# A change to a kernel

A Trainium2 kernel in raw Bass. Each change is traced through the code before it is run; then its result is given, and at the end why.

## The inputs

The reference program's inputs, by name, type and shape:

~~~text
x: float32 [64, 32, 256]
ctx_1024: float32 [64, 257, 256]
mask_BxS2_bf1: bool [64, 257]
L0_xattn_ln_x_g: float32 [256]
L0_xattn_ln_x_b: float32 [256]
L0_xattn_ln_l_g: float32 [256]
L0_xattn_ln_l_b: float32 [256]
L0_xattn_qn_g: float32 [64]
L0_xattn_kn_g: float32 [64]
L0_xattn_Wq: float32 [256, 1024]
L0_xattn_Wkv: float32 [256, 2048]
L0_xattn_Wout: float32 [1024, 256]
L0_xattn_bout: float32 [256]
L0_attn_Wq: float32 [256, 256]
L0_attn_Wk: float32 [256, 256]
L0_attn_Wv: float32 [256, 256]
L0_attn_Wo: float32 [256, 256]
L0_attn_qn_w: float32 [16]
L0_attn_kn_w: float32 [16]
L0_ffn_gate_w: float32 [256, 64]
L0_ffn_shared_gate_w: float32 [256, 1]
L0_ffn_shared_gate_up_w: float32 [256, 1024]
L0_ffn_shared_down_w: float32 [512, 256]
L0_ffn_expert_gate_up_w: float32 [64, 256, 256]
L0_ffn_expert_down_w: float32 [64, 128, 256]
L1_xattn_wq: float32 [256, 16, 64]
L1_xattn_wk: float32 [256, 16, 64]
L1_xattn_wv: float32 [256, 16, 64]
L1_xattn_wo: float32 [16, 64, 256]
L1_xattn_bo: float32 [256]
L1_attn_c_attn_w: float32 [768, 256]
L1_attn_c_attn_b: float32 [768]
L1_attn_q2l_w: float32 [32, 16]
L1_attn_q2l_b: float32 [32]
L1_attn_kv2l_w: float32 [32, 16]
L1_attn_kv2l_b: float32 [32]
L1_attn_l2o_w: float32 [16, 32]
L1_attn_l2o_b: float32 [16]
L1_attn_wqk_w: float32 [32, 32]
L1_attn_wqk_b: float32 [32]
L1_attn_cproj_w: float32 [256, 256]
L1_attn_cproj_b: float32 [256]
L1_ffn_weight: float32 [256, 256]
L1_ffn_aux_weight1: float32 [256, 256]
L1_ffn_aux_weight2: float32 [256, 256]
L1_ffn_bias: float32 [256]
~~~

## The kernel

This version passes the check below. Parts that the changes do not touch are left out, as marked.

~~~python
from collections import namedtuple
from contextlib import ExitStack, contextmanager
import numpy as np
import concourse.bass as bass
from concourse import mybir
F32 = mybir.dt.float32
BF16 = mybir.dt.bfloat16
U32 = mybir.dt.uint32
F32R = mybir.dt.float32r
U8 = mybir.dt.uint8
ALU = mybir.AluOpType
ACT = mybir.ActivationFunctionType
AX = mybir.AxisListType
P = 128
B, S, D = 64, 32, 256
NT = B * S // P
BT = P // S
FC = D // P
H, DH = 16, 64
INNER = H * DH
# ... lines 21 to 28 left out
LN_EPS = 1e-5
# ... lines 30 to 36 left out
class Kit:
    def __init__(self, nc, ctx, dram):
# ... lines 39 to 41 left out
        self.X = ctx.enter_context(nc.sbuf_tensor("residual", [P, NT, D], F32))
        self.ident = ctx.enter_context(nc.sbuf_tensor("ident", [P, P], F32))
        self.ident16 = ctx.enter_context(nc.sbuf_tensor("ident16", [P, P], BF16))
        self.neg_half = ctx.enter_context(nc.sbuf_tensor("neg_half", [P, 2 * H], F32))
# ... lines 46 to 67 left out
    def sems(self, stage, names):
        return named({n: self.semaphore(f"{stage}_{n}") for n in names.split()})
# ... lines 70 to 73 left out
def hold(engine, sem, value, passed):
    engine.wait_ge(sem, value)
    engine.sem_inc(passed, 1)
def row_stats(nc, dve, rows, stats, mean_var, stats_done, aggr_done, base=0):
# ... lines 78 to 82 left out
def inv_root(nc, pool, neg_half, out, value, scale, shift, op, done_scaled, n_scaled, done):
    nc.gpsimd.tensor_scalar(out, value, scale, shift, ALU.mult, op).then_inc(done_scaled, 1)
    pool.wait_ge(done_scaled, n_scaled)
    nc.gpsimd.tensor_tensor(out, out, neg_half, ALU.pow).then_inc(done, 1)
class Norm:
    def __init__(self, kit, stage, stack):
        self.kit, self.nc = kit, kit.nc
# ... lines 90 to 103 left out
    def ready(self, dve, count=1):
        dve.wait_ge(self.s.rstd, count)
    def rows(self, out, n, rstd=None):
        rstd = self.m.rstd[:, bass.ds(n, 1)] if rstd is None else rstd
# ... lines 108 to 128 left out
        self.kit, self.weights = kit, weights
# ... lines 130 to 151 left out
def keyed_vector(front, dve):
    kit, nc, m, s, wk = front.kit, front.kit.nc, front.m, front.s, front.weights.mk
    RB, KEYS, ROWS, NK = front.RB, front.KEYS, front.ROWS, front.NK
    rows_bank, norm_bank, key_bank, raw_in = front.rows_bank, front.norm_bank, front.key_bank, front.raw_in
    def norm_stats(n, k, loads):
        if isinstance(n, int):
            past(dve, s.aggr, n * KF)
        dve.wait_ge(raw_in[k], loads * 16)
        for c in range(KF):
            nc.vector.bn_stats(m.stats[:, c, :], m.raw[:, k, c, :]).then_inc(s.stats, 1)
        hold(dve, s.stats, (n + 1) * KF, s.passed_dve)
        for c in range(KF):
            nc.vector.bn_aggr(m.mv[:, k, c, :], m.stats[:, c, :]).then_inc(s.aggr, 1)
    def norm_rows(n, k, b):
        dve.wait_ge(s.rstd, n + 1)
        if not isinstance(n, int) or n >= RB:
            dve.wait_ge(s.rT_ps, n + (1 - RB))
            dve.wait_ge(s.r_lo, n + (1 - RB))
        for c in range(KF):
            nc.vector.scalar_tensor_tensor(m.rows[:, b, c, :], m.raw[:, k, c, :], m.mv[:, k, c, 0:1], wk.g_x[:],
                                           ALU.subtract, ALU.mult).then_inc(s.cent, 1)
        dve.wait_ge(s.cent, (n + 1) * KF)
        for c in range(KF):
            nc.vector.scalar_tensor_tensor(m.rows[:, b, c, :], m.rows[:, b, c, :], m.rstd[:, k, c:c + 1], wk.b_x[:],
                                           ALU.mult, ALU.add).then_inc(s.rows, 1)
# ... lines 177 to 190 left out
    return named(dict(norm_stats=norm_stats, norm_rows=norm_rows, rows_low=rows_low, keys=keys, key_sums=key_sums))
def keyed_pool(front, pool):
    kit, nc, m, s, wk = front.kit, front.kit.nc, front.m, front.s, front.weights.mk
    RB, KEYS, ROWS, NK = front.RB, front.KEYS, front.ROWS, front.NK
    rows_bank, norm_bank, key_bank, raw_in = front.rows_bank, front.norm_bank, front.key_bank, front.raw_in
    def rstd(n, k):
        hold(pool, s.aggr, (n + 1) * KF, s.passed_pool)
        inv_root(nc, pool, kit.neg_half[:, 0:KF], m.rstd[:, k, :], m.mv[:, k, :, 1], 1.0, LN_EPS, ALU.add, s.eps, n + 1, s.rstd)
# ... lines 199 to 209 left out
    return named(dict(rstd=rstd, key_norms=key_norms, last_key=last_key))
def keyed_scalar(front, act):
    kit, nc, m, s, wk = front.kit, front.kit.nc, front.m, front.s, front.weights.mk
# ... lines 213 to 237 left out
def keyed_tensor(front, pe):
    kit, nc, m, s, wk = front.kit, front.kit.nc, front.m, front.s, front.weights.mk
# ... lines 240 to 283 left out
    def norms_T(n):
        pe.wait_ge(s.rk3, n * 4 + 4)
        pe.wait_ge(s.sums, n + 1)
        for t in range(KF):
            mm = nc.tensor.matmul(norm_bank[:, t * P:(t + 1) * P], m.rk3[:, t, :], kit.ident16[:], start=True, stop=True)
        mm.then_inc(s.rkT_ps, 1)
    def spread(n):
        pe.wait_ge(s.rkT, n + 1)
        for e in range(2):
            for i in range(2):
                rows = slice(DH * i, DH * i + S)
# ... lines 295 to 298 left out
def latent_queries(kit, cross, front, ahead):
    nc, d = kit.nc, kit.dram
    X = kit.X
    XP = 4
# ... lines 303 to 309 stand in the diff
            g_l=([P, D], F32), b_l=([P, D], F32), g_x=([B, D], F32), b_x=([B, D], F32), gain=([P, 4], F32),
            wq=([P, FC, INNER], F32), wk=([P, FC, INNER], F32), cent=([P, 2, D], F32), ln=([P, 2, D], F32), hi=([P, 2, D], F32R), lo=([P, 2, D], F32R),
            lnT=([P, 2, FC, P], F32), ksq=([P, INNER], F32), qsq=([P, INNER], F32), q=([P, 2, INNER], F32), key=([P, 2, INNER], F32),
            ssk=([P, 2, H], F32), ssq=([P, 2, H], F32), rq=([P, 2, H], F32), rk=([P, 2, H], F32),
            qT=([P, 2, BT, NP_, S], F32), kT=([P, 2, BT, NP_, S], F32), last=([B, D], F32), mvl=([B, 1, 2], F32), rl=([B, 1], F32),
# ... lines 315 to 321 stand in the diff
        ln_stored, qT_stored, kT_stored = kit.pair("lat", "ln_stored"), kit.pair("lat", "qT_stored"), kit.pair("lat", "kT_stored")
        def past(engine, sem, value):
            if not isinstance(value, int) or value > 0:
                engine.wait_ge(sem, value)
        with nc.Block(no_gpsimd_drain=True) as block:
            @block.sync
            def _(sp):
                x_tiles = d.x.rearrange("(t p) d -> p t d", p=P)
                def rows(i):
                    part = slice(i * NT // XP, (i + 1) * NT // XP)
# ... lines 332 to 339 stand in the diff
                        sp.dma_start(m.gain[half * DH:(half + 1) * DH, i:i + 1], g.unsqueeze(1)).then_inc(s.w_in, 16)
                rows(1)
                sp.dma_start(m.wk[:], d.Wkv[:, 0:INNER].rearrange("(f p) n -> p f n", p=P)).then_inc(s.wk_in, 16)
                for i in range(2, XP):
                    rows(i)
                sp.dma_start(m.last[:], d.ctx[:, CTX - 1, :]).then_inc(s.last_in, 16)
                for sb, src in ((m.g_x, d.ln_x_g), (m.b_x, d.ln_x_b)):
                    sp.dma_start(sb[:], src.partition_broadcast(B)).then_inc(s.last_in, 16)
# ... lines 348 to 350 left out
                sp.dma_start(m.valid[:], d.mask).then_inc(s.valid_in, 16)
                for u in range(NT // 2):
                    for k in range(2):
                        n = u * 2 + k
                        sp.wait_ge(s.hi, n + 1)
                        sp.dma_start(d.lat_hi[n], m.hi[:, k, :].bitcast(F32)).then_inc(ln_stored[k], 16)
                        sp.wait_ge(s.lo, n + 1)
                        sp.dma_start(d.lat_lo[n], m.lo[:, k, :].bitcast(F32)).then_inc(ln_stored[k], 16)
# ... lines 359 to 361 left out
                        sp.wait_ge(s.kT, (n + 1) * 2)
                        sp.dma_start(d.kT0[:, bass.ts(n, BT)], m.kT[:, k]).then_inc(kT_stored[k], 16)
                sp.wait_ge(s.last_hi, 2)
                sp.wait_ge(s.last3, 1)
                sp.dma_start(d.last_parts, m.last3[:].bitcast(F32)).then_inc(s.last_out, 16)
# ... lines 367 to 374 left out
                sp.wait_ge(fs.set, 4)
# ... lines 376 to 380 left out
            def _(dve):
                f = keyed_vector(front, dve)
                nc.vector.memset(kit.neg_half[:], -0.5).then_inc(s.half, 1)
                nc.vector.memset(m.mask[:], 0.0).then_inc(s.set, 1)
                def moments(tiles):
                    for t in tiles:
                        dve.wait_ge(x_in[t * XP // NT], 16)
                        nc.vector.bn_stats(m.stats[:, t, :], X[:, t, :]).then_inc(s.stats, 1)
                    for t in tiles:
                        dve.wait_ge(s.stats, t + 1)
                        nc.vector.bn_aggr(m.mv[:, t, :], m.stats[:, t, :]).then_inc(s.aggr, 1)
                def variances(tiles, count):
                    part = slice(tiles.start, tiles.stop)
                    dve.wait_ge(s.r1, count)
                    nc.vector.tensor_tensor(m.var2[:, part], m.r1[:, part], m.r1[:, part], ALU.mult).then_inc(s.r1sq, 1)
                    dve.wait_ge(s.r1sq, count)
                    nc.vector.tensor_tensor(m.var2[:, part], m.var2[:, part], m.mv[:, part, 1], ALU.mult).then_inc(s.var2, 1)
                def roots(tiles, count):
                    part = slice(tiles.start, tiles.stop)
                    dve.wait_ge(s.r2, count)
                    nc.vector.tensor_tensor(m.r[:, part], m.r1[:, part], m.r2[:, part], ALU.mult).then_inc(s.r, 1)
# ... lines 402 to 412 stand in the diff
                    dve.sem_inc(kT_stored[k], 16)
                def normed(n, k):
                    nc.vector.scalar_tensor_tensor(m.cent[:, k, :], X[:, n, :], m.mv[:, n, 0:1], m.g_l[:], ALU.subtract, ALU.mult).then_inc(s.cent, 1)
                    dve.wait_ge(s.cent, n + 1)
                    if not isinstance(n, int) or n >= 2:
                        dve.wait_ge(s.lnT_ps, n + (-1))
                        dve.wait_ge(s.lo, n + (-1))
                    nc.vector.scalar_tensor_tensor(m.ln[:, k, :], m.cent[:, k, :], m.r[:, bass.ds(n, 1)], m.b_l[:], ALU.mult, ALU.add).then_inc(s.ln_ready, 1)
# ... lines 421 to 429 stand in the diff
                def queries(n, k):
                    dve.wait_ge(s.rq, n + 1)
                    dve.wait_ge(s.q_copied, n + 1)
                    scaled(m.q[:, k, :], m.rq[:, k, :], s.qh)
                def keys(n, k):
                    dve.wait_ge(s.rk, n + 1)
                    dve.wait_ge(s.k_copied, n + 1)
                    scaled(m.key[:, k, :], m.rk[:, k, :], s.kh)
                def queries_T(n, k, stores):
                    dve.wait_ge(qT_stored[k], stores * 16)
                    dve.wait_ge(s.qT_ps, n * 2 + 1)
                    nc.vector.tensor_scalar(m.qT[:, k, :, 0:HP, :], kit.psum(6).rearrange("p (a b t) -> p b a t", a=HP, b=BT), m.gain[:, 2:3], None, ALU.mult).then_inc(s.qT_low, 1)
                def biased(n):
                    return nc.vector.tensor_tensor(X[:, n, :], X[:, n, :], cross.m.bo[:], ALU.add)
                def step(n):
                    k = n % 2
                    query_sums(n + 1, 1 - k)
                    keys(n, k)
# ... lines 448 to 502 stand in the diff
                queries_T(n, 0, u + 1)
                f.norm_stats(2, 0, 2)
                f.rows_low(0, 0)
                key_sums(n + 1, 1)
                queries(n + 1, 1)
                for t in range(n - 2, n + 2):
                    added = biased(t)
# ... lines 510 to 513 left out
                f.norm_stats(3, 1, 2)
# ... lines 515 to 528 left out
            def _(pool):
                f = keyed_pool(front, pool)
                nc.gpsimd.memset(fm.one[:], 1.0).then_inc(fs.set, 1)
                nc.gpsimd.memset(fm.tails[:].bitcast(F32), 0.0).then_inc(fs.set, 1)
                nc.gpsimd.memset(fm.rk3[:], 0.0).then_inc(fs.set, 1)
                nc.gpsimd.memset(fm.rkb[:], 1.0).then_inc(fs.set, 1)
                def first_roots(tiles, calls):
                    part = slice(tiles.start, tiles.stop)
                    hold(pool, s.aggr, tiles.stop, s.passed)
                    inv_root(nc, pool, kit.neg_half[:, 0:len(tiles)], m.r1[:, part], m.mv[:, part, 1], 1.0, LN_EPS, ALU.add, s.eps, calls + 1, s.r1)
                def second_roots(tiles, calls, count):
                    part = slice(tiles.start, tiles.stop)
                    hold(pool, s.var2, count, s.passed)
                    inv_root(nc, pool, kit.neg_half[:, 0:len(tiles)], m.r2[:, part], m.var2[:, part], 1.0, LN_EPS, ALU.add, s.eps, calls + 1, s.r2)
                pool.wait_ge(s.half, 1)
# ... lines 544 to 553 stand in the diff
                def step(n):
                    inverse_norms(n + 1, 1 - n % 2)
                    low(n + 2, n % 2, n // 2 + 2)
# ... lines 557 to 585 stand in the diff
                f.last_key(0, 0)
                f.last_key(1, 1)
                f.rstd(2, 0)
                f.rstd(3, 1)
                f.key_norms(0)
            @block.scalar
            def _(act):
                f = keyed_scalar(front, act)
                def rows_T(n, k):
                    act.wait_ge(s.lnT_ps, n + 1)
                    nc.scalar.copy(m.lnT[:, k].rearrange("p f t -> p (f t)"), kit.psum(0)[:, 0:FC * P]).then_inc(s.lnT, 1)
                def high(n, k, stores):
                    act.wait_ge(s.ln_ready, n + 1)
                    act.wait_ge(ln_stored[k], stores * 32)
                    nc.scalar.copy(m.hi[:, k, :], m.ln[:, k, :]).then_inc(s.hi, 1)
# ... lines 601 to 607 left out
                def key_squares(n, k):
                    act.wait_ge(s.k_ps, n + 1)
                    past(act, s.kss, n)
                    nc.scalar.activation(m.ksq[:], kit.bank[1][:].rearrange("p a t -> p (a t)"), ACT.Square).then_inc(s.k_sq, 1)
                    if not isinstance(n, int) or n >= 2:
                        act.wait_ge(s.kT_ps, n * 2 + (-2))
                    nc.scalar.copy(m.key[:, k, :], kit.bank[1][:].rearrange("p a t -> p (a t)")).then_inc(s.k_copied, 1)
                def queries_T(n, k, stores):
                    act.wait_ge(qT_stored[k], stores * 16)
                    act.wait_ge(s.qT_ps, n * 2 + 2)
                    nc.scalar.activation(m.qT[:, k, :, HP:NP_, :], kit.psum(7).rearrange("p (a b t) -> p b a t", a=HP, b=BT), ACT.Identity, scale=m.gain[:, 2:3]).then_inc(s.qT_high, 1)
                def keys_T(n, k, stores):
                    act.wait_ge(kT_stored[k], stores * 16)
                    for i, bank in enumerate((1, 6)):
                        act.wait_ge(s.kT_ps, n * 2 + (i + 1))
                        nc.scalar.copy(m.kT[:, k, :, i * HP:(i + 1) * HP, :], kit.psum(bank).rearrange("p (a b t) -> p b a t", a=HP, b=BT)).then_inc(s.kT, 1)
                def last_rows():
                    act.wait_ge(s.lastn, 1)
                    for i in range(2):
                        nc.scalar.copy(m.last3[:, i, :], m.lastn[:]).then_inc(s.last_hi, 1)
                    act.wait_ge(s.lastT_ps, 1)
                    nc.scalar.copy(m.lastT[:], kit.psum(0)[:, 0:FC * B].rearrange("p (f t) -> p f t", f=FC)).then_inc(s.lastT, 1)
                def last_squares():
                    act.wait_ge(s.kl_ps, 1)
                    act.wait_ge(s.split, 2)
                    nc.scalar.activation(m.high[0:B, 0, :], kit.bank[2][0:B].rearrange("p a t -> p (a t)"), ACT.Square).then_inc(s.kl_sq, 1)
                    nc.scalar.copy(m.high[0:B, 1, :], kit.bank[2][0:B].rearrange("p a t -> p (a t)")).then_inc(s.kl_copied, 1)
                high(0, 0, 1)
                rows_T(0, 0)
                ahead(act)
                high(1, 1, 1)
                rows_T(1, 1)
                query_squares(0, 0)
                key_squares(0, 0)
                def step(n):
                    k, u = n % 2, n // 2
                    query_squares(n + 1, 1 - k)
# ... lines 645 to 655 stand in the diff
                act.wait_ge(fs.cent, 2 * KF)
                front.raw(act, 2, 0)
                front.raw(act, 3, 1)
                query_squares(NT - 1, 1)
                key_squares(NT - 1, 1)
# ... lines 661 to 671 left out
                act.wait_ge(fs.cent, 3 * KF)
# ... lines 673 to 676 left out
                f.key_sums(1)
                f.norms_T(0)
                act.wait_ge(fs.set, 4)
                f.spread(0)
# ... lines 681 to 688 stand in the diff
                    for f in range(FC):
                        mm = nc.tensor.transpose(kit.psum(0)[:, f * P:(f + 1) * P], m.ln[:, k, f * P:(f + 1) * P], kit.ident[:])
                    mm.then_inc(s.lnT_ps, 1)
                def product(lhsT, rows, bank, w, done):
                    for half in range(2):
                        for f in range(FC):
                            mm = nc.tensor.matmul(kit.psum(bank + half)[0:rows, :], lhsT[:, f, :], w[:, f, half * 512:(half + 1) * 512], start=(f == 0), stop=(f == FC - 1))
                    mm.then_inc(done, 1)
                def queries(n, k):
                    pe.wait_ge(s.lnT, n + 1)
                    past(pe, s.q_copied, n)
                    product(m.lnT[:, k], P, 4, m.wq, s.q_ps)
                def keys(n, k):
                    past(pe, s.k_copied, n)
                    product(m.lnT[:, k], P, 2, m.wk, s.k_ps)
                def columns(rows, bank, size, done):
                    for a in range(HP):
                        mm = nc.tensor.transpose(kit.psum(bank)[:, a * size:(a + 1) * size], rows[:, a * P:(a + 1) * P], kit.ident[0:size, 0:size])
                    mm.then_inc(done, 1)
                def queries_T(n, k):
                    pe.wait_ge(s.qh, n + 1)
                    past(pe, s.kT, n * 2)
# ... lines 711 to 713 left out
                def keys_T(n, k):
                    pe.wait_ge(s.kh, n + 1)
                    columns(m.key[:, k, 0:HP * P], 1, P, s.kT_ps)
                    pe.wait_ge(s.qT_low, n + 1)
# ... lines 718 to 755 stand in the diff
                for n in range(NT - 2):
                    step(n)
                queries(NT - 1, 1)
# ... lines 759 to 764 stand in the diff
                keys_T(NT - 2, 0)
                pe.wait_ge(s.k_copied, NT)
                f.keys(0, 0, 0, early_banks)
                f.keys(0, 0, 1, early_banks)
# ... lines 769 to 775 left out
                pe.wait_ge(s.kT, NT * 2)
# ... lines 777 to 785 left out
                pe.wait_ge(fs.kT, 2 * front.KEYS)
                f.spread(0)
class CrossWeights:
    def __init__(self, kit, stack, stage, keyed):
        self.kit, self.keyed = kit, keyed
        self.m = kit.buffers(stack, wv=([P, FC, INNER], F32), wo=([P, NP_, D], F32), bo=([P, D], F32))
        if keyed:
            self.mk = kit.buffers(stack, wk_hi=([P, FC, INNER], F32R), wk_lo=([P, FC, INNER], F32R), sel=([P, 2, P], BF16),
                                  g_x=([P, D], F32), b_x=([P, D], F32), heads=([P, 2, S], F32))
            self.loaded, self.count = kit.semaphore(f"{stage}_loaded"), 16 * 6
        else:
            self.mp = kit.buffers(stack, wkT=([P, NP_, D], F32))
            self.first, self.first_count = kit.semaphore(f"{stage}_first"), 16 * 2
            self.loaded, self.count = kit.semaphore(f"{stage}_loaded"), 16 * 2
# ... lines 800 to 814 left out
def cross_keyed(kit, stage, weights, front, plain, after):
    nc, d = kit.nc, kit.dram
    X, wm, wk = kit.X, weights.m, weights.mk
# ... lines 818 to 1111 left out
def cross_plain(kit, stage, kept, weights, plain, norm, turning, after):
    nc, d = kit.nc, kit.dram
    X, wm, wkT = kit.X, weights.m, weights.mp.wkT
# ... lines 1115 to 1117 left out
    with kit.memory() as st:
# ... lines 1119 to 1149 left out
        with nc.Block(no_gpsimd_drain=True) as block:
# ... lines 1151 to 1169 left out
            def _(dve):
# ... lines 1171 to 1216 left out
                def step(g, j, n, inside, more):
                    if inside:
                        maxima(n + 1, 0)
                        if more and j == 6:
                            queries_T(turn(g + 1), 2, ALL)
                        probs_low(n)
                        softmax(n + 1)
                        if g == 0 and j in (0, 3):
                            total(GN + j // 3)
                        if g == 0 and j in (1, 3):
                            added(GN + j // 3)
                        if more and j == 4:
                            normed_rows(g + 1, turn(g + 1), ALL)
                    elif more:
                        queries_T(turn(g + 1), 4, ALL)
                        queries(g + 1)
                        probs_low(n)
                        maxima(n + 1, 0)
                        softmax(n + 1)
                    else:
                        probs_low(n)
                def last(g):
# ... lines 1239 to 1307 left out
                def step(g, j, n, inside, more):
                    if n + 2 < B:
                        differences(n + 2)
                    if more and j == 4:
                        inverse(g + 1, turn(g + 1), ALL)
                    if more and j == 5:
                        bias(g + 1)
                    if g > 0 and j == 1:
                        after.root(pool, (g - 1) * GN, GN, g - 1)
                    ahead(g, j)
                    if n + 2 < B:
                        parts(n + 2)
# ... lines 1320 to 1336 left out
            def _(act):
# ... lines 1338 to 1365 left out
                def step(g, j, n, inside, more):
                    if inside:
                        if more and j == 5:
                            rows_T(turn(g + 1), ALL)
                        if more and j == 6:
                            queries_T(turn(g + 1), 1, ALL)
                        probs_high(n)
                        exps(n + 1, 0)
                        exps(n + 1, 1)
                        mixed(n, j)
                    elif more:
                        queries_T(turn(g + 1), 3, ALL)
                        queries(g + 1)
                        probs_high(n)
                        exps(n + 1, 0)
                        mixed(n, j)
                        exps(n + 1, 1)
                    else:
                        probs_high(n)
                        mixed(n, j)
                def last(g):
# ... lines 1387 to 1500 left out
                def step(g, j, n, inside, more):
                    if inside:
                        scores(n + 1, 0)
                        if more and j == 5:
                            rows_T(g + 1, ALL, n)
                        if more and j == 6:
                            queries_T(turn(g + 1), 1, ALL, n)
                            queries_T(turn(g + 1), 2, ALL, n)
                        probs_T(n)
                        scores(n + 1, 1)
                        if j == 0:
                            past(pe, s.x_add, g * GN)
                        if more and j == 5:
                            pe.wait_ge(s.xlT, turn(g + 1) + 1)
                        if more and j == 6:
                            pe.wait_ge(s.q_act, turn(g + 1) * 2 + 1)
                            pe.wait_ge(s.q_dve, turn(g + 1) * 2 + 1)
                        mix(n)
                    elif more:
                        queries_T(turn(g + 1), 3, ALL, n)
                        queries_T(turn(g + 1), 4, ALL, n)
                        queries(g + 1)
                        probs_T(n)
                        scores(n + 1, 0)
                        mix(n)
                        scores(n + 1, 1)
                    else:
                        probs_T(n)
                        mix(n)
# ... lines 1530 to 1543 left out
class PlainWeights:
    rotary = False
    def __init__(self, kit, stack, later, queries_in):
        self.kit, self.flat = kit, kit.buffers(later, flat=([P, FC * 4 * D], F32)).flat
        gain = kit.buffers(stack, gain=([P, 2], F32)).gain
# ... lines 1549 to 1551 left out
        self.zeroed, self.loaded, self.count = kit.semaphore("plain_zeroed"), kit.semaphore("plain_loaded"), 16 * (4 + 2 * BT)
# ... lines 1553 to 1564 left out
class RotaryWeights:
    rotary = True
    def __init__(self, kit, stack):
        self.kit = kit
# ... lines 1569 to 1571 left out
        self.zeroed, self.loaded, self.count = kit.semaphore("rotary_zeroed"), kit.semaphore("rotary_loaded"), 16 * (5 + 8)
# ... lines 1573 to 1577 left out
        for src, dst in ((d.cprojT.rearrange("(f p) n -> p f n", p=P), m.wo[:]), (d.cprojb.partition_broadcast(P), m.bo[:]),
                         (d.cos, m.cos[:]), (d.sin, m.sin[:]), (d.causal, m.causal[:])):
# ... lines 1580 to 1584 left out
class RotaryProducts:
    def __init__(self, kit, stack, weights):
        self.kit, self.out = kit, weights
# ... lines 1588 to 1591 left out
        self.count = 16 * 11
# ... lines 1593 to 1595 left out
        for src, dst in ((d.kvb.unsqueeze(1), m.kvb[:]), (d.kv2l.unsqueeze(1).to_broadcast([32, 8, 16]), m.kvr[:]), (d.l2oT.unsqueeze(1).to_broadcast([32, 8, 16]), m.lor[:]),
                         (d.blk, m.blk[:]), (d.cw.rearrange("(c p) n -> p c n", p=P), m.cw[:])):
            engine.dma_start(dst, src).then_inc(s.loaded, 16)
        for i, src in enumerate((d.q2lT, d.kv2lT)):
            engine.dma_start(m.rep[:, i], src.unsqueeze(0).to_broadcast([8, 16, 32])).then_inc(s.loaded, 16)
        for src, dst in ((d.cb, m.cb[:]), (d.q2lb.partition_broadcast(P), m.qlb[:]), (d.kvb.partition_broadcast(P), m.klb[:]), (d.l2ob.partition_broadcast(P), m.lob[:])):
            engine.dma_start(dst, src).then_inc(s.loaded, 16)
    def take(self, dve):
        nc, kit, m, s, w = self.kit.nc, self.kit, self.m, self.s, self.out.m.w
# ... lines 1605 to 1616 left out
        nc, kit, s, w = self.kit.nc, self.kit, self.s, self.out.m.w
# ... lines 1618 to 1622 left out
        nc, kit, m, s = self.kit.nc, self.kit, self.m, self.s
# ... lines 1624 to 1630 left out
    def high(self, act):
# ... lines 1632 to 1653 left out
        nc, kit, m, s = self.kit.nc, self.kit, self.m, self.s
# ... lines 1655 to 1676 left out
def self_attention(kit, stage, weights, norm, ahead, extra, after):
    nc = kit.nc
    X = kit.X
    rotary, wm = weights.rotary, weights.m
    LS = S ** -0.5
    EV = D // H
# ... lines 1683 to 1685 left out
    with kit.stage() as st:
# ... lines 1687 to 1689 left out
        if rotary:
            r = kit.buffers(st, one=([P, P], BF16), causal=([P, HC, S], BF16),
                            lat=([P, 2 * H, S], F32), turn=([P, 2 * H, S], F32), qrT=([P, 512], F32), qb=([P, 1], F32))
# ... lines 1693 to 1709 left out
        with nc.Block(no_gpsimd_drain=True) as block:
# ... lines 1711 to 1769 left out
                def step(n, has):
                    if n == -4:
                        constants()
                    if has(1):
                        shifted(n + 1)
                    if has(-1):
                        add(n - 1)
                    if has(1):
                        softmax(n + 1)
                    if has(6):
                        if n + 6 == NT - GN:
                            norm.ready(dve, NG)
                        rows(n + 6)
                    if has(3):
                        queries_keys(n + 3)
                    if has(4):
                        if rotary:
                            cosines(n + 4)
                        else:
                            key_sums(n + 4)
                    if n == -2:
                        for t in range(NT - GN, NT):
                            norm.tile(dve, t)
# ... lines 1793 to 1801 left out
            def _(pool):
                def inner(n):
                    if rotary:
                        pool.wait_ge(s.lat, n * 2 + 2)
                        past(pool, s.qk, n)
                        lat, turn = (x[:].rearrange("p h (i e) -> p h i e", e=2) for x in (r.lat, r.turn))
# ... lines 1808 to 1816 left out
                def step(n, has):
                    if rotary and has(2):
                        bias(n + 2)
                    if has(4):
                        inner(n + 4)
                    if n == 0:
                        norm.root(pool, NT - GN, GN, NG - 1)
                    if has(-2) and n % GN == 1:
                        after.root(pool, n - 3, GN, (n - 3) // GN)
# ... lines 1826 to 1837 left out
            def _(act):
# ... lines 1839 to 1856 left out
                def values(n):
# ... lines 1858 to 1861 left out
                    src = kit.psum(1)[:, D:2 * D].rearrange("p (a i e) -> p a i e", i=2, e=EV)
# ... lines 1863 to 1892 left out
                def step(n, has):
                    if has(2):
                        queries_T(n + 2)
                    if has(1):
                        exps(n + 1)
                    if has(2):
                        keys_T(n + 2)
                    if has(5):
                        rows_T(n + 5)
                    if has(0):
                        mix_T(n)
                    if rotary and has(2):
                        latent_T(n + 2)
                    if has(4):
                        values(n + 4)
                        inner(n + 4)
                    if extra is not None and n == -4:
                        extra.first_copy(act)
                    if extra is not None and n == -3:
                        extra.second_copy(act)
# ... lines 1913 to 1995 left out
                def step(n, has):
                    if has(1):
                        scores(n + 1)
                    if has(2):
                        queries_keys_T(n + 2, has(3))
                    if has(5):
                        rows_T(n + 5)
                    if has(-1):
                        output(n - 1)
                    if has(0):
                        mix(n, has(1))
                    if rotary and has(2):
                        latent_T(n + 2)
                    if has(4):
                        values(n + 4)
                        project(n + 4)
                    if extra is not None and n == -4:
                        extra.first_product(pe)
                    if extra is not None and n == -3:
                        extra.second_product(pe)
# ... lines 2016 to 2019 left out
class MapWeights:
    def __init__(self, kit, stack):
        self.kit = kit
        self.m = kit.buffers(stack, wT=([P, FC, D], F32), a1T=([P, FC, D], F32), a2=([P, FC, D], F32), b=([P, D], F32), a12=([P, FC, D], F32), w=([P, FC, D], F32))
        self.loaded, self.count = kit.semaphore("map_loaded"), 64
# ... lines 2025 to 2028 left out
        for sb, src in ((m.wT, d.weightT), (m.a1T, d.aux1T), (m.a2, d.aux2)):
# ... lines 2030 to 2048 left out
def tanh_map(kit, weights, norm):
    nc, d = kit.nc, kit.dram
    X = kit.X
# ... lines 2052 to 2129 left out
class MixtureWeights:
    def __init__(self, kit, stack):
        self.kit = kit
        self.m = kit.buffers(stack, wg=([P, FC, E_ + 1], F32), sgu=([P, FC, 2 * IS], F32), sd=([P, IS // P, D], F32), before=([P, P], F32),
                             rank=([P, NT], F32), first=([P, E_], F32), anti=([P, P], F32))
        self.loaded, self.count = kit.semaphore("moe_loaded"), 112
    def load(self, engine):
        m, d = self.m, self.kit.dram
        for sb, src in ((m.wg, d.gates_w), (m.sgu, d.shared_gu), (m.sd, d.shared_down)):
            engine.dma_start(sb[:], src.rearrange("(f p) n -> p f n", p=P)).then_inc(self.loaded, 16)
        for sb, src in ((m.before, d.before), (m.rank, d.rank), (m.first, d.first), (m.anti, d.anti)):
            engine.dma_start(sb[:], src).then_inc(self.loaded, 16)
class ExpertWeights:
    def __init__(self, kit, stack):
        self.kit = kit
        m = kit.buffers(stack, wgu=([P, E_ // 2, FC, 2 * I_], F32), wd=([I_, E_ // 2, D], F32))
        self.wgu, self.wd = m
        self.loaded, self.count = kit.semaphore("experts_early"), 2 * 16 * (E_ // 2)
# ... lines 2148 to 2153 left out
        self.kit = kit
# ... lines 2155 to 2166 left out
def route(kit, weights, norm, kept, early, routed):
    nc, d = kit.nc, kit.dram
    X = kit.X
# ... lines 2170 to 2612 left out
def build(nc, dram):
    d = dram
    with ExitStack() as ctx:
        kit = Kit(nc, ctx, dram)
        with kit.stage() as outer:
# ... lines 2618 to 2620 left out
            with kit.stage() as st:
                plain = PlainWeights(kit, st, outer, queries_in)
                with kit.stage() as inner:
                    kit.last_kT = inner.enter_context(nc.sbuf_tensor("last_kT", [P, NP_, B], F32))
                    cross = CrossWeights(kit, inner, "xa0", True)
# ... lines 2626 to 2631 left out
            with kit.stage() as st:
                turning = RotaryWeights(kit, st)
                with kit.stage() as inner:
                    cross = CrossWeights(kit, inner, "xa1", False)
                    cross_plain(kit, "xa1", kept, cross, plain, norms.lq1, turning, norms.sa1)
                last = MapWeights(kit, st)
                self_attention(kit, "sa1", turning, norms.sa1, last.load, last, norms.map)
                tanh_map(kit, last, norms.map)
def kernel(**inputs):
# ... lines 2641 to 2676 left out
    for i in ("hi", "lo"):
        lat = nc.dram_tensor(f"scratch_lat_{i}", (B * S, D), F32, kind="Internal").ap()
# ... lines 2679 to 2691 left out
~~~

## The check

Each version is built for the chip and then run in the instruction-level simulator with its race detector on. The run must end, and the outputs must be finite and agree with the reference within bounds. A version can fail by a data race, a semaphore race, a deadlock, NaN or inf, wrong values, a read of memory that it has not written, or a refusal by the build. The simulator fills memory that was never written with NaN and refuses most reads of bytes that still belong to an earlier tile.

## Change 1, to the kernel above

~~~diff
--- before.py
+++ after.py
@@ -303,7 +303,8 @@
     HP = NP_ // 2
     fm, fs = front.m, front.s
     early_banks = [kit.psum(2), kit.psum(3)]
-    FIRST, REST = range(NT // XP), range(NT // XP, NT)
+    FIRST, MIDDLE, LAST = range(NT // XP), range(NT // XP, NT // 2), range(NT // 2, NT)
+    LATER = 4
     with kit.stage() as st:
         m = kit.buffers(
             st, stats=([P, NT + 1, 6], F32), mv=([P, NT, 2], F32), r1=([P, NT], F32), var2=([P, NT], F32), r2=([P, NT], F32), r=([P, NT], F32),
@@ -315,7 +316,7 @@
             lastn=([B, D], F32), lastT=([P, FC, B], F32), ssl=([B, H], F32), rkl=([B, H], F32), last3=([B, 3, D], F32R),
             valid=([B, CTX], U8), mask=([B, KF * P + S + LEFT], BF16), sel=([P, 2, P], F32))
         m = named({**m._asdict(), "high": fm.kT[:, 0].rearrange("p a r -> p (a r)")[:, 0:FC * INNER].rearrange("p (f n) -> p f n", f=FC)})
-        s = kit.sems("lat", "w_in wk_in last_in valid_in half set ident16 stats aggr eps r1 r1sq var2 r2 r gain cent ln_ready hi lo lnT_ps lnT k_ps k_sq k_copied kss "
+        s = kit.sems("lat", "norm_in w_in wk_in last_in valid_in half set ident16 stats aggr eps r1 r1sq var2 r2 r gain cent ln_ready hi lo lnT_ps lnT k_ps k_sq k_copied kss "
                      "q_ps q_sq q_copied qss rq_scaled rq rk_scaled rk qh kh qT_ps qT_low qT_high kT_ps kT last_cent passed lastn last_hi last3 lastT_ps lastT kl_ps kl_sq "
                      "kl_copied kl_ss rkl_scaled rkl klh klT_ps klT masked mask_out last_out sel_in high split")
         x_in = kit.several("lat", "x_in", XP)
@@ -332,8 +333,8 @@
                     sp.dma_start(X[:, part, :], x_tiles[:, part, :]).then_inc(x_in[i], 16)
                 rows(0)
                 for sb, src in ((m.g_l, d.ln_l_g), (m.b_l, d.ln_l_b)):
-                    sp.dma_start(sb[:], src.partition_broadcast(P)).then_inc(s.w_in, 16)
-                sp.dma_start(kit.ident[:], d.ident).then_inc(s.w_in, 16)
+                    sp.dma_start(sb[:], src.partition_broadcast(P)).then_inc(s.norm_in, 16)
+                sp.dma_start(kit.ident[:], d.ident).then_inc(s.norm_in, 16)
                 sp.dma_start(m.wq[:], d.Wq.rearrange("(f p) n -> p f n", p=P)).then_inc(s.w_in, 16)
                 for half in range(2):
                     for i, g in enumerate((d.qn_g, d.kn_g)):
@@ -402,11 +403,8 @@
                     dve.wait_ge(s.r, count)
                 moments(FIRST)
                 variances(FIRST, 1)
-                dve.wait_ge(s.w_in, 128)
-                nc.vector.tensor_copy(kit.ident16[:], kit.ident[:]).then_inc(s.ident16, 1)
-                nc.vector.scalar_tensor_tensor(m.gain[:, 2:3], m.gain[:, 0:1], DH ** -0.5, m.gain[:, 1:2], ALU.mult, ALU.mult).then_inc(s.gain, 1)
                 roots(FIRST, 1)
-                dve.wait_ge(s.gain, 1)
+                dve.wait_ge(s.norm_in, 48)
                 for k in range(2):
                     dve.sem_inc(ln_stored[k], 32)
                     dve.sem_inc(qT_stored[k], 16)
@@ -421,9 +419,13 @@
                 def query_sums(n, k):
                     dve.wait_ge(s.q_sq, n + 1)
                     nc.vector.tensor_reduce(m.ssq[:, k, :], m.qsq[:].rearrange("p (h e) -> p h e", h=H), AX.X, ALU.add).then_inc(s.qss, 1)
+                    dve.wait_ge(s.qss, n + 1)
+                    nc.vector.tensor_scalar(m.rq[:, k, :], m.ssq[:, k, :], 1.0 / DH, 1e-16, ALU.mult, ALU.max).then_inc(s.rq_scaled, 1)
                 def key_sums(n, k):
                     dve.wait_ge(s.k_sq, n + 1)
                     nc.vector.tensor_reduce(m.ssk[:, k, :], m.ksq[:].rearrange("p (h e) -> p h e", h=H), AX.X, ALU.add).then_inc(s.kss, 1)
+                    dve.wait_ge(s.kss, n + 1)
+                    nc.vector.tensor_scalar(m.rk[:, k, :], m.ssk[:, k, :], 1.0 / DH, 1e-16, ALU.mult, ALU.max).then_inc(s.rk_scaled, 1)
                 def scaled(rows, inverse, done):
                     nc.vector.tensor_tensor(rows.rearrange("p (h e) -> p h e", h=H), rows.rearrange("p (h e) -> p h e", h=H),
                                             inverse.unsqueeze(2).to_broadcast([rows.shape[0], H, DH]), ALU.mult).then_inc(done, 1)
@@ -448,55 +450,68 @@
                     queries_T(n, k, n // 2 + 1)
                     key_sums(n + 1, 1 - k)
                     if n == 1:
-                        roots(REST, 2)
+                        roots(MIDDLE, 2)
+                    if n == 5:
+                        roots(LAST, 3)
                     if n + 3 < NT:
                         normed(n + 3, 1 - k)
                     queries(n + 1, 1 - k)
-                    if n >= 2:
-                        biased(n - 2)
+                    if 6 <= n < 12:
+                        biased(2 * n - 12)
+                        biased(2 * n - 11)
                 normed(0, 0)
                 normed(1, 1)
-                moments(REST)
+                dve.wait_ge(s.w_in, 80)
+                nc.vector.tensor_copy(kit.ident16[:], kit.ident[:]).then_inc(s.ident16, 1)
+                nc.vector.scalar_tensor_tensor(m.gain[:, 2:3], m.gain[:, 0:1], DH ** -0.5, m.gain[:, 1:2], ALU.mult, ALU.mult).then_inc(s.gain, 1)
+                moments(MIDDLE)
                 normed(2, 0)
                 query_sums(0, 0)
                 key_sums(0, 0)
+                dve.wait_ge(s.gain, 1)
                 queries(0, 0)
                 step(0)
-                variances(REST, 2)
+                variances(MIDDLE, 2)
+                step(1)
+                moments(LAST)
+                f.norm_stats(0, 0, 1)
+                step(2)
+                variances(LAST, 3)
                 dve.wait_ge(s.last_in, 48)
                 row_stats(nc, dve, [m.last[:]], m.stats[0:B, NT:NT + 1, :], m.mvl, s.stats, s.aggr, NT)
-                f.norm_stats(0, 0, 1)
-                step(1)
+                step(3)
                 f.norm_stats(1, 1, 1)
+                step(4)
+                step(5)
                 dve.wait_ge(s.wk_in, 16)
                 nc.vector.tensor_scalar(m.high.bitcast(U32), m.wk[:].bitcast(U32), HIGH, None, ALU.bitwise_and).then_inc(s.high, 1)
+                step(6)
+                dve.wait_ge(cross.loaded, cross.count)
                 dve.wait_ge(s.high, 1)
                 nc.vector.tensor_copy(cross.mk.wk_hi[:], m.high).then_inc(s.split, 1)
-                dve.wait_ge(cross.loaded, cross.count)
-                step(2)
+                nc.vector.scalar_tensor_tensor(m.lastn[:], m.last[:], m.mvl[:, 0, 0:1], m.g_x[:], ALU.subtract, ALU.mult).then_inc(s.last_cent, 1)
+                dve.wait_ge(s.last_cent, 1)
+                dve.wait_ge(s.r2, 4)
+                nc.vector.scalar_tensor_tensor(m.lastn[:], m.lastn[:], m.rl[:, 0:1], m.b_x[:], ALU.mult, ALU.add).then_inc(s.lastn, 1)
+                step(7)
                 nc.vector.tensor_tensor(cross.mk.wk_lo[:], m.wk[:], m.high, ALU.subtract).then_inc(s.split, 1)
+                step(8)
+                dve.wait_ge(s.kl_sq, 1)
+                nc.vector.tensor_reduce(m.ssl[:], m.high[0:B, 0, :].rearrange("p (h e) -> p h e", h=H), AX.X, ALU.add).then_inc(s.kl_ss, 1)
                 dve.wait_ge(s.sel_in, 16)
                 nc.vector.tensor_copy(cross.mk.sel[:], m.sel[:]).then_inc(s.split, 1)
-                nc.vector.scalar_tensor_tensor(m.lastn[:], m.last[:], m.mvl[:, 0, 0:1], m.g_x[:], ALU.subtract, ALU.mult).then_inc(s.last_cent, 1)
-                dve.wait_ge(s.last_cent, 1)
-                dve.wait_ge(s.r2, 3)
-                nc.vector.scalar_tensor_tensor(m.lastn[:], m.lastn[:], m.rl[:, 0:1], m.b_x[:], ALU.mult, ALU.add).then_inc(s.lastn, 1)
-                step(3)
-                f.norm_rows(0, 0, 0)
-                step(4)
-                dve.wait_ge(s.kl_sq, 1)
-                nc.vector.tensor_reduce(m.ssl[:], m.high[0:B, 0, :].rearrange("p (h e) -> p h e", h=H), AX.X, ALU.add).then_inc(s.kl_ss, 1)
-                step(5)
+                step(9)
                 dve.wait_ge(s.rkl, 1)
                 dve.wait_ge(s.kl_copied, 1)
                 scaled(m.high[0:B, 1, :], m.rkl[:], s.klh)
-                step(6)
+                step(10)
                 dve.wait_ge(s.klT_ps, 1)
                 nc.vector.tensor_copy(kit.last_kT[:].rearrange("p a b -> p (a b)"), kit.psum(1)).then_inc(s.klT, 1)
-                step(7)
+                f.norm_rows(0, 0, 0)
+                step(11)
                 f.norm_rows(1, 1, 1)
-                for n in range(8, NT - 2):
-                    step(n)
+                step(12)
+                step(13)
                 n, u = NT - 2, NT // 2 - 1
                 keys(n, 0)
                 query_sums(n + 1, 1)
@@ -544,10 +559,10 @@
                 first_roots(FIRST, 0)
                 second_roots(FIRST, 1, 1)
                 def inverse_norms(n, k):
-                    hold(pool, s.qss, n + 1, s.passed)
-                    inv_root(nc, pool, kit.neg_half[:, 0:H], m.rq[:, k, :], m.ssq[:, k, :], 1.0 / DH, 1e-16, ALU.max, s.rq_scaled, n + 1, s.rq)
-                    hold(pool, s.kss, n + 1, s.passed)
-                    inv_root(nc, pool, kit.neg_half[:, 0:H], m.rk[:, k, :], m.ssk[:, k, :], 1.0 / DH, 1e-16, ALU.max, s.rk_scaled, n + 1, s.rk)
+                    pool.wait_ge(s.rq_scaled, n + 1)
+                    nc.gpsimd.tensor_tensor(m.rq[:, k, :], m.rq[:, k, :], kit.neg_half[:, 0:H], ALU.pow).then_inc(s.rq, 1)
+                    pool.wait_ge(s.rk_scaled, n + 1)
+                    nc.gpsimd.tensor_tensor(m.rk[:, k, :], m.rk[:, k, :], kit.neg_half[:, 0:H], ALU.pow).then_inc(s.rk, 1)
                 def low(n, k, stores):
                     hold(pool, s.hi, n + 1, s.passed)
                     nc.gpsimd.tensor_tensor(m.lo[:, k, :], m.ln[:, k, :], m.hi[:, k, :].bitcast(F32), ALU.subtract).then_inc(s.lo, 1)
@@ -557,29 +572,34 @@
                 low(0, 0, 1)
                 low(1, 1, 1)
                 inverse_norms(0, 0)
-                first_roots(REST, 2)
+                first_roots(MIDDLE, 2)
                 inverse_norms(1, 1)
-                second_roots(REST, 3, 2)
+                second_roots(MIDDLE, 3, 2)
                 low(2, 0, 2)
                 step(1)
+                first_roots(LAST, 4)
+                step(2)
+                second_roots(LAST, 5, 3)
+                f.rstd(0, 0)
+                step(3)
                 hold(pool, s.aggr, NT + 1, s.passed)
-                inv_root(nc, pool, kit.neg_half[0:B, 0:1], m.rl[:], m.mvl[:, :, 1], 1.0, LN_EPS, ALU.add, s.eps, 5, s.r2)
-                f.rstd(0, 0)
-                step(2)
+                inv_root(nc, pool, kit.neg_half[0:B, 0:1], m.rl[:], m.mvl[:, :, 1], 1.0, LN_EPS, ALU.add, s.eps, 7, s.r2)
+                step(4)
                 f.rstd(1, 1)
-                step(3)
-                step(4)
-                hold(pool, s.kl_ss, 1, s.passed)
-                inv_root(nc, pool, kit.neg_half[0:B, 0:H], m.rkl[:], m.ssl[:], 1.0 / DH, 1e-16, ALU.max, s.rkl_scaled, 1, s.rkl)
                 step(5)
-                hold(pool, s.last_hi, 1, s.passed)
-                nc.gpsimd.tensor_tensor(m.last3[:, 2, :], m.lastn[:], m.last3[:, 0, :].bitcast(F32), ALU.subtract).then_inc(s.last3, 1)
-                step(6)
                 pool.wait_ge(s.set, 1)
                 hold(pool, s.valid_in, 16, s.passed)
                 for at, rows in ((0, slice(0, KF * P)), (KF * P + S, slice(KF * P, CTX))):
                     nc.gpsimd.tensor_scalar(m.mask[:, at:at + rows.stop - rows.start], m.valid[:, rows], 1.0, MASKED, ALU.subtract, ALU.mult).then_inc(s.masked, 1)
-                for n in range(7, NT - 2):
+                step(6)
+                step(7)
+                step(8)
+                hold(pool, s.kl_ss, 1, s.passed)
+                inv_root(nc, pool, kit.neg_half[0:B, 0:H], m.rkl[:], m.ssl[:], 1.0 / DH, 1e-16, ALU.max, s.rkl_scaled, 1, s.rkl)
+                step(9)
+                hold(pool, s.last_hi, 1, s.passed)
+                nc.gpsimd.tensor_tensor(m.last3[:, 2, :], m.lastn[:], m.last3[:, 0, :].bitcast(F32), ALU.subtract).then_inc(s.last3, 1)
+                for n in range(10, NT - 2):
                     step(n)
                 inverse_norms(NT - 1, 1)
                 hold(pool, s.klT, 1, s.passed)
@@ -645,11 +665,11 @@
                     high(n + 2, k, u + 2)
                     rows_T(n + 2, k)
                     key_squares(n + 1, 1 - k)
-                    if n == 4:
+                    if n == 4 + LATER:
                         last_squares()
                     queries_T(n, k, u + 1)
                     keys_T(n, k, u + 1)
-                    if n == 3:
+                    if n == 3 + LATER:
                         last_rows()
                 for n in range(NT - 2):
                     step(n)
@@ -681,8 +701,7 @@
             @block.tensor
             def _(pe):
                 f = keyed_tensor(front, pe)
-                pe.wait_ge(s.w_in, 128)
-                pe.wait_ge(s.ident16, 1)
+                pe.wait_ge(s.norm_in, 48)
                 def rows_T(n, k):
                     pe.wait_ge(s.ln_ready, n + 1)
                     past(pe, s.lnT, n)
@@ -718,38 +737,39 @@
                     columns(m.key[:, k, HP * P:INNER], 6, P, s.kT_ps)
                 def last_rows_T():
                     pe.wait_ge(s.lastn, 1)
-                    pe.wait_ge(s.lnT, 6)
+                    pe.wait_ge(s.lnT, 6 + LATER)
                     for part in range(FC):
                         mm = nc.tensor.transpose(kit.psum(0)[:, part * B:(part + 1) * B], m.lastn[:, part * P:(part + 1) * P], kit.ident[0:B, 0:B])
                     mm.then_inc(s.lastT_ps, 1)
                 def last_keys_T():
                     pe.wait_ge(s.klh, 1)
-                    pe.wait_ge(s.kT, 7 * 2)
+                    pe.wait_ge(s.kT, (7 + LATER) * 2)
                     for a in range(NP_):
                         mm = nc.tensor.transpose(kit.psum(1)[:, a * B:(a + 1) * B], m.high[0:B, 1, a * P:(a + 1) * P], kit.ident[0:B, 0:B])
                     mm.then_inc(s.klT_ps, 1)
                 def step(n):
                     k = n % 2
-                    if n == 5:
+                    if n == 5 + LATER:
                         pe.wait_ge(s.kl_copied, 1)
                     queries(n + 1, 1 - k)
-                    if n == 4:
+                    if n == 4 + LATER:
                         pe.wait_ge(s.lastT, 1)
                     rows_T(n + 2, k)
                     keys(n + 1, 1 - k)
-                    if n == 4:
+                    if n == 4 + LATER:
                         pe.wait_ge(s.q_copied, n + 2)
                         product(m.lastT, B, 4, m.wk, s.kl_ps)
                     queries_T(n, k)
-                    if n == 7:
+                    if n == 7 + LATER:
                         pe.wait_ge(s.klT, 1)
                     keys_T(n, k)
-                    if n == 3:
+                    if n == 3 + LATER:
                         last_rows_T()
-                    if n == 6:
+                    if n == 6 + LATER:
                         last_keys_T()
                 rows_T(0, 0)
                 rows_T(1, 1)
+                pe.wait_ge(s.w_in, 80)
                 queries(0, 0)
                 pe.wait_ge(s.wk_in, 16)
                 keys(0, 0)
@@ -759,6 +779,7 @@
                 keys(NT - 1, 1)
                 pe.wait_ge(cross.loaded, cross.count)
                 pe.wait_ge(s.split, 3)
+                pe.wait_ge(s.ident16, 1)
                 pe.wait_ge(s.q_copied, NT)
                 f.rows_T(0, 0)
                 queries_T(NT - 2, 0)
~~~

### Trace

1. Hunks in order.
- Ranges: `REST` becomes `MIDDLE` and `LAST`; `LATER = 4`.
- Semaphores: `norm_in` added; `g_l`, `b_l` and `ident` loads now count there, not in `w_in`.
- DVE prologue: `ident16` copy and `gain` product move after `normed(1, 1)`; the `sem_inc` block now follows `norm_in` 48.
- DVE sums: `query_sums`/`key_sums` also write `m.rq`/`m.rk` and increment `rq_scaled`/`rk_scaled`.
- DVE schedule: roots at n 1 and 5; `biased` two tiles per step for 6 <= n < 12; `norm_stats`, `wk_hi`, `wk_lo`, `lastn`, `cross.loaded` wait and `norm_rows` move.
- Pool: `inverse_norms` only does the power; roots, mask, `rkl` and `last3` move.
- ACT and PE: last-row work four steps later; PE waits `norm_in`, then `w_in` 80, then `ident16` late.

2. Do the load counts match? `norm_in` gets three DMAs, 48. `w_in` keeps `wq` and the four `gain` columns (2 halves by 2), 5 × 16 = 80. The old 128 was 8 × 16. `normed(0, 0)` reads `g_l`/`b_l` behind `dve.wait_ge(s.norm_in, 48)`; PE `rows_T` reads `ident` behind its own wait at 48; `queries(0, 0)` reads `wq` behind 80. The counts agree.

3. Is ACT's read of `m.gain[:, 2:3]` still ordered, now that `dve.sem_inc(qT_stored[k], 16)` comes before the product? ACT `queries_T(0)` waits `qT_ps` 2; PE increments that after `pe.wait_ge(s.qh, n + 1)`; `qh` comes from `queries(0, 0)`, issued after `dve.wait_ge(s.gain, 1)`. The chain is closed by that gain wait. `ident16` is closed on PE by `pe.wait_ge(s.ident16, 1)` before `f.rows_T(0, 0)`.

4. Statistics with NT = 16: FIRST 0..3, MIDDLE 4..7, LAST 8..15. `eps` targets run 1, 2, 3, 4, 5, 6, then 7 for `rl`. `r2` is 1, 2, 3, then 4 for `rl`, which `dve.wait_ge(s.r2, 4)` matches. `var2` holds are 1, 2, 3; `aggr` holds are 4, 8, 16, 17. `normed(4)` comes in step(1) after `roots(MIDDLE, 2)`; `normed(8)` comes in step(5) after `roots(LAST, 3)`. Every tile has its root before use.

5. Could the early order of Pool and DVE deadlock? Pool's `inverse_norms(1)` follows `first_roots(MIDDLE)`, needing `aggr` 8, which `moments(MIDDLE)` gives before step(0). `second_roots(MIDDLE)` needs `var2` 2, issued by DVE after step(0). `first_roots(LAST)` needs `aggr` 16, issued after step(1); DVE step(1) needs `lo` 3 and `rq` 3, both supplied by Pool before that hold. `second_roots(LAST)` follows Pool step(2), matching `variances(LAST, 3)` after DVE step(2). No cycle in these.

6. The scaled sums. DVE writes `rq[:, k]` after `wait_ge(s.qss, n + 1)`; Pool powers it after `rq_scaled` n + 1; DVE reads it after `rq` n + 1. The slot is rewritten two tiles later; DVE has by then waited for the power and, in `queries_T`, for `qT_ps`, which PE increments after its wait on the multiply's `qh`. The operand forms (tensor_scalar with two immediates, SBUF) are ones already used here.

7. Last rows, shifted by four. `lastn` is made after step(6); PE `last_rows_T` at n = 7 waits `lnT` 10, which rows_T(9) of step 7 gives. `last_squares` at ACT n = 8 waits `split` 2, given by `wk_lo` after DVE step(7). PE takes `kl_ps` in step 8 and waits `kl_copied` at n = 9. `rkl` is made by Pool after step(8); DVE waits for it after step(9). `last_keys_T` at n = 10 waits `kT` 22 = 11 × 2, and PE step 11 waits `klT`. The order is consistent.

8. `biased` coverage: n = 6 gives tiles 0 and 1, n = 8 gives 4 and 5, n = 11 gives 10 and 11; the tail loop `range(n - 2, n + 2)` with n = 14 gives 12..15. Each tile is added once. X[:, 0..11] were last read by `normed` at or before step(8) for tile 11, ahead of the add in step(11).

9. Is `cross.m.bo` loaded before the first `biased`? The instruction is `tensor_tensor(X[:, n, :], X[:, n, :], cross.m.bo[:], ALU.add)`. Among the six loads counted by `cross.loaded` is room for exactly `wv`, `wo`, `bo`, `g_x`, `b_x`, `heads`. Before the change, `dve.wait_ge(cross.loaded, cross.count)` stood directly before `step(2)`, the first step with a `biased`. Now the order is `step(6)` and then `dve.wait_ge(cross.loaded, cross.count)`. Step(6) meets `if 6 <= n < 12` and issues `biased(0)` and `biased(1)`, so two adds read `bo` before any DVE wait for its DMA.

10. Could another chain order it? DVE's waits up to step(6) are on `norm_in`, `w_in`, `x_in`, `last_in`, `wk_in`, `raw_in`, `qT_stored` and compute semaphores. The printed PE wait on `cross.loaded` stands after its step loop, and Pool's printed steps have none. The lines that issue the load are left out, as are a few ACT lines. Even an earlier issue need not help: the Trainium skill's DMA page says completion is not FIFO per issuing engine, and only the full count means a DMA's data has landed. Neither `last_in` nor a `qT_stored` count covers `bo`.

11. Other readers of those weights: `lastn` reads `m.g_x` of this stage behind `last_in` 48, and `norm_rows(0)` reads `wk.g_x` after the moved wait. Both are covered.

12. Weighing: the counts, roots and late rows close. The certain fault is the write of `bo` by its load against the reads in `biased(0)` and `biased(1)`, unordered on every schedule. By step(6) the load has probably landed in simulated time, so values may well be right and a NaN read is less likely than a report from the race detector. The forecast is a data race on `bo`.

Verdict before the run: it fails with a data race (chance of passing: 6 in 100).

### Result

The version failed with a data race.

~~~text
RaceCondition: Single-core race (core 0)
READ(bo_75) without proper synchronization with prior op WRITE(bo_75) that updates xa0_loaded to 48, but this READ only waited on xa0_loaded >= 0. The prior op is SDMA packets on HWDGE queue of Activation (qActDynamicHW) engines 0,1,2,3,4,5,6,7,8,9,10,11,12,13,14,15 (#2 on engine 0).
Prior Instruction I-1125 : ACT DMACopy out=[dt.float32@bo_75_set:[[256, 128], [1, 256]]] in=[dt.float32@in_bout_set:[[0, 128], [1, 256]]] queue=qActDynamicHW mode=Copy oob_is_err=True cce_op=AluOpType.bypass single_packet=False ant_dge_precooked=True  update:S[xa0_loaded]+=16
Current Instruction I-633 : DVE TensorTensor out=[dt.float32@residual_set:[[4096, 128], [1, 256]]] in=[dt.float32@residual_set:[[4096, 128], [1, 256]], dt.float32@bo_75_set:[[256, 128], [1, 256]]] op=AluOpType.add 
~~~

## Why change 1 failed

Another version passed the same check. Against the failing version:

~~~diff
--- before.py
+++ after.py
@@ -485,8 +485,8 @@
                 step(5)
                 dve.wait_ge(s.wk_in, 16)
                 nc.vector.tensor_scalar(m.high.bitcast(U32), m.wk[:].bitcast(U32), HIGH, None, ALU.bitwise_and).then_inc(s.high, 1)
+                dve.wait_ge(cross.loaded, cross.count)
                 step(6)
-                dve.wait_ge(cross.loaded, cross.count)
                 dve.wait_ge(s.high, 1)
                 nc.vector.tensor_copy(cross.mk.wk_hi[:], m.high).then_inc(s.split, 1)
                 nc.vector.scalar_tensor_tensor(m.lastn[:], m.last[:], m.mvl[:, 0, 0:1], m.g_x[:], ALU.subtract, ALU.mult).then_inc(s.last_cent, 1)
~~~

The change moves the bias adds and the wait that guarded them by different amounts. `biased(n)` reads `cross.m.bo[:]`. In the earlier kernel `dve.wait_ge(cross.loaded, cross.count)` stood directly before `step(2)`, the first step with an add (`if n >= 2`).

The changed step adds under `if 6 <= n < 12`, so `step(6)` issues `biased(0)` and `biased(1)`, while the wait comes on the line after `step(6)`. No printed earlier DVE wait concerns `xa0_loaded`.

The message says the same: the DVE add I-633 reads `bo_75` having waited only on `xa0_loaded >= 0`, while the ACT-queue load I-1125 brings that semaphore to 48. That is the third of six loads; `cross.count` is 96.

The repair removes the wait after `step(6)` and puts it before, so the full 96 precedes both adds. That cures the fault, since all six loads have then landed.

The rule comes from the DMA page of the Trainium skill: only the full semaphore count means a DMA's data has landed, and completion is not FIFO per issuing engine. A chip is exposed too: nothing holds the add until `bo` arrives, though by `step(6)` the load has likely finished. Stale values on a chip: not run.

The trace in hindsight. The forecast was right, by the cause in the message. Step 9 decided it, by setting the moved wait beside the new range `6 <= n < 12`; step 10 ruled out cover from other semaphores. Recounted: `norm_in` 48, `w_in` 80, `eps` up to 7, `r2` 4, tiles 0 to 11 then 12 to 15, `kT` 22. Step 10 rested on left-out lines for where the load is issued; the message now shows the ACT queue. Step 12's view that the values may be right stays not run. The version that passed differs from the failing one by the moved wait alone, so the doubts on deadlock, roots and late rows in steps 3 to 8 are settled for the simulator only.

To carry over. When a schedule change moves both a consumer and the one wait that guards its DMA-loaded operand, find the first trip on which the consumer now runs and check that the wait still precedes that trip on the same engine.
